# A change to a kernel

A Trainium2 kernel in raw Bass. Each change is traced through the code before it is run; then its result is given, and at the end why.

## The inputs

From the reference program:

~~~python
kernel_name = 'mk_sandwich_d2_jaxref_r4_b7c72c'
~~~

The reference program's inputs, by name, type and shape:

~~~text
L0_attn_x: float32 [8, 512, 512]
L0_ffn_factors: float32 [8, 512, 512]
L0_ffn_bias: float32 [512]
L1_attn_norm_scale: float32 [512]
L1_attn_split_scale: float32 [512]
L1_attn_Wq: float32 [512, 512]
L1_attn_Wk: float32 [128, 512]
L1_attn_Wv: float32 [128, 512]
L1_attn_Wo: float32 [512, 512]
L1_ffn_gate_w: float32 [1408, 512]
L1_ffn_up_w: float32 [1408, 512]
L1_ffn_down_w: float32 [512, 1408]
L1_ffn_gate_s: float32 [1408]
L1_ffn_up_s: float32 [1408]
L1_ffn_down_s: float32 [512]
~~~

## The kernel

This version passes the check below. Parts that the changes do not touch are left out, as marked.

~~~python
from contextlib import ExitStack
import concourse.bass as bass
from concourse import mybir
P = 128
B = 8
N = 512
T = N // P
HEADS = 8
GROUPS = 2
DH = 64
HPG = HEADS // GROUPS
INTER = 1408
# ... lines 13 to 26 left out
def rows_of(dram, b):
    if isinstance(b, int):
        return dram[b, :, :].rearrange("(t p) n -> p t n", p=P)
    return dram[bass.ds(b, 1), :, :].rearrange("a (t p) n -> p (a t) n", p=P)
# ... lines 31 to 34 left out
        last = nc.tensor.matmul(out, lhsT, rhs, start=(n == 0), stop=(n == len(pairs) - 1))
# ... lines 36 to 56 left out
def row_scales(nc, s, pool, mv, ve, rs, shift, exponent, step, at):
    nc.gpsimd.tensor_scalar(ve, mv[:, :, 1], EPS, None, ALU.add)
    nc.gpsimd.tensor_scalar(shift, mv[:, :, 0], -1.0, None, ALU.mult).then_inc(step, 1)
    pool.wait_ge(step, at + 1)
    nc.gpsimd.tensor_tensor(rs, ve, exponent, ALU.pow).then_inc(step, 1)
    pool.wait_ge(step, at + 2)
    return nc.gpsimd.tensor_tensor(shift, shift, rs, ALU.mult)
class FirstNorm:
    def __init__(self, nc, s, stack, name):
        def sb(what, shape):
            return stack.enter_context(nc.sbuf_tensor(f"{name}_{what}", shape, F32, side="right"))
        def sem(what):
            return s.stack.enter_context(nc.semaphore(f"{name}_{what}"))
        self.bn, self.mv = sb("bn", [P, T, 6]), sb("mv", [P, T, 2])
        self.ve, self.rs, self.shift = sb("ve", [P, T]), sb("rs", [P, T]), sb("shift", [P, T])
        self.own_bn, self.stats = sem("own_bn"), sem("stats")
        self.pool_step, self.scales = sem("pool_step"), sem("scales")
    def statistics(self, nc, dve, tiles):
        for t in range(T):
            last = nc.vector.bn_stats(self.bn[:, t, :], tiles[t])
        last.then_inc(self.own_bn, 1)
        dve.wait_ge(self.own_bn, 1)
        for t in range(T):
            last = nc.vector.bn_aggr(self.mv[:, t, :], self.bn[:, t, :])
        last.then_inc(self.stats, 1)
    def row_scales(self, nc, s, pool):
        pool.wait_ge(self.stats, 1)
        row_scales(nc, s, pool, self.mv, self.ve[:, :], self.rs[:, :], self.shift[:, :],
                   s.minus_half[:, :], self.pool_step, 0).then_inc(self.scales, 1)
def column_attention(nc, s, x_in, factors, following):
    with ExitStack() as ctx:
        def sb(name, shape, dt=F32):
            return ctx.enter_context(nc.sbuf_tensor(name, shape, dt))
        def sem(name):
            return s.stack.enter_context(nc.semaphore("a0_" + name))
# ... lines 92 to 101 left out
        bn = sb("bn", [P, T, 6])
        mv = sb("mv", [P, T, 2])
# ... lines 104 to 117 left out
        x_loaded = [sem("x_loaded0"), sem("x_loaded1")]
        factor_loaded, factor_used = sem("factor_loaded"), sem("factor_used")
        own_bn, stats = sem("own_bn"), sem("stats")
        pool_step, scales = sem("pool_step"), sem("scales")
# ... lines 122 to 127 left out
        ctx_normed, added = sem("ctx_normed"), sem("added")
# ... lines 129 to 131 left out
        def _(sp):
            def load_x(b, p):
                dst = s.x[:, b * T:(b + 1) * T, :] if isinstance(b, int) else s.x[:, bass.ds(b * T, T), :]
                sp.dma_start(dst, rows_of(x_in, b)).then_inc(x_loaded[p], 16)
            load_x(0, 0)
            def load(b, p, first, last):
                if not last:
                    sp.wait_ge(x_loaded[p], (b - p) * 8 + 16)
                    load_x(b + 1, 1 - p)
                if first:
                    sp.dma_start(s.factor_sum[:, :, :], rows_of(factors, b)).then_inc(factor_loaded, 16)
                else:
                    sp.wait_ge(factor_loaded, b * 16)
                    sp.wait_ge(factor_used, b)
                    sp.dma_start(factor[:, :, :], rows_of(factors, b)).then_inc(factor_loaded, 16)
            over_batches(sp, load)
        @block.gpsimd
        def _(pool):
            pool.sem_inc(added, 2)
            def scales_of(b):
                wait_alone(pool, s, stats, b + 1)
                row_scales(nc, s, pool, mv, ve[:, :], rs[:, :], shift[:, :], s.minus_half[:, :],
                           pool_step, b * 2).then_inc(scales, 1)
# ... lines 155 to 162 left out
            def output_scales(b):
                wait_alone(pool, s, ostats, b + 1)
                row_scales(nc, s, pool, omv, ove[:, :], ors[:, :], oshift[:, :], s.minus_half[:, :],
                           opool, b * 2).then_inc(oscales, 1)
            def add(b, t):
                pool.wait_ge(ctx_normed, b * T + t + 1 + T)
                x = tile_of(s.x, b * T + t)
                nc.gpsimd.tensor_tensor(x, x, normed[:, t % 2, :], ALU.add).then_inc(added, 1)
# ... lines 171 to 179 left out
                        scales_of(b + 1)
                    if before == 2:
                        add(b - 2, t)
                if not last:
                    for t in range(T):
                        lo_of(b + 1, 1 - p, t)
            over_batches_two_behind(pool, body)
# ... lines 187 to 194 stand in the diff
            def exp(b, p, t):
                act.wait_ge(max_ready, b * T + t + 1)
                if not (isinstance(b, int) and b == 0):
                    act.wait_ge(turn_ready, b * 8 - 4 + t + 1 )
                nc.scalar.activation(prob[:, t, :], score[t % 2][:, :], ACT.Exp,
                                     bias=neg_max[:, p * T + t:p * T + t + 1], scale=1.0,
                                     accum_out=row_sum[:, p * T + t:p * T + t + 1]).then_inc(exp_ready, 1)
# ... lines 202 to 207 left out
            def norm(b, t):
# ... lines 209 to 212 left out
                else:
                    act.wait_ge(added, b * T + t + 1)
                nc.scalar.activation(normed[:, t % 2, :], context[t][:, :], ACT.Identity,
                                     bias=oshift[:, t:t + 1], scale=ors[:, t:t + 1]).then_inc(ctx_normed, 1)
# ... lines 217 to 229 left out
        def _(dve):
            def stats_of(b, p):
                n = b // 2 if isinstance(b, int) else None
                dve.wait_ge(x_loaded[p], (b - p) * 8 + 16)
                for t in range(T):
                    last = nc.vector.bn_stats(bn[:, t, :], tile_of(s.x, b * T + t))
                last.then_inc(own_bn, 1)
                wait_alone(dve, s, own_bn, b + 1)
                for t in range(T):
                    last = nc.vector.bn_aggr(mv[:, t, :], bn[:, t, :])
                last.then_inc(stats, 1)
            def normalised(b, p, tiles):
                if tiles[0] == 0:
                    dve.wait_ge(scales, b + 1)
                for t in tiles:
                    nc.vector.tensor_scalar(xn[:, p, t, :], tile_of(s.x, b * T + t), mv[:, t, 0:1],
# ... lines 246 to 264 left out
            def output_stats(b, t):
                dve.wait_ge(ctx_ready, (b + 1) * T + t + 1)
                last = nc.vector.bn_stats(obn[:, t, :], context[t][:, :])
                if t == T - 1:
                    last.then_inc(own_obn, 1)
                    wait_alone(dve, s, own_obn, b + 1)
                    for t in range(T):
                        last = nc.vector.bn_aggr(omv[:, t, :], obn[:, t, :])
                    last.then_inc(ostats, 1)
            stats_of(0, 0)
            normalised(0, 0, range(T))
            hi_of_xn(0, 0)
            def body(b, p, first, last):
                for t in range(T):
                    maximum(b, p, t)
                    lo_of(b, p, t)
                    if t == 0 and not last:
                        stats_of(b + 1, 1 - p)
# ... lines 283 to 289 left out
                                                ALU.add).then_inc(factor_used, 1)
                    if t >= 2 and not last:
                        normalised(b + 1, 1 - p, (0, 1) if t == 2 else (2, 3))
                    inverse(b, p, t)
                if not last:
                    hi_of_xn(b + 1, 1 - p)
                for t in range(T):
                    if not first:
# ... lines 298 to 307 stand in the diff
                nc.vector.tensor_tensor(x, x, normed[:, t % 2, :], ALU.add).then_inc(last_added, 1)
        @block.tensor
        def _(pe):
            def scores(b, p, t, first):
                if t == 0:
                    pe.wait_ge(xh_ready, (b + 1) * T)
                    pe.wait_ge(xl_ready, (b + 1) * T)
                if not (first and t < 2):
# ... lines 316 to 320 left out
            def turn(b, p, g, first):
# ... lines 322 to 327 left out
                for k in range(T):
                    at = slice(k * P, (k + 1) * P)
                    src = xn[:, p, g, at] if g < T else prob[:, g - T, at]
                    last = nc.tensor.transpose(turned[g % 2][:, at], src, s.identity[:, :])
# ... lines 332 to 342 left out
                for t in range(T):
                    scores(b, p, t, first)
                    turn(b, p, t, first)
                for t in range(T):
                    if not first:
                        contexts(b - 1, 1 - p, t)
                    turn(b, p, T + t, first)
# ... lines 350 to 356 stand in the diff
        def sem(name):
            return s.stack.enter_context(nc.semaphore("f0_" + name))
        mh = sb("mh", [P, T, N], F32R)
        ml = sb("ml", [P, T, N], F32R)
        bias_rows = sb("bias_rows", [P, N])
        xn = sb("xn2", [P, 2, T, N])
        xth = sb("xth2", [P, 2, T, N], F32R)
# ... lines 364 to 366 left out
        bn, mv, ve, rs, shift = norm_in.bn, norm_in.mv, norm_in.ve, norm_in.rs, norm_in.shift
# ... lines 368 to 372 left out
        turned = [ctx.enter_context(nc.psum_tensor(f"turned2_{i}", [P, N], F32)) for i in range(2)]
        mix = [ctx.enter_context(nc.psum_tensor(f"mix{i}", [P, N], F32)) for i in range(T)]
        bias_loaded, weights = sem("bias_loaded"), sem("weights")
        own_bn, stats, pool_step, scales = norm_in.own_bn, norm_in.stats, norm_in.pool_step, norm_in.scales
        xn_ready, turn_ready, hi_ready, lo_ready = (
            sem("xn_ready"), sem("turn_ready"), sem("hi_ready"), sem("lo_ready"))
        mix_ready, mixed_ready, own_obn, ostats, opool, oscales = (
            sem("mix_ready"), sem("mixed_ready"), sem("own_obn"), sem("ostats"), sem("opool"), sem("oscales"))
        normed_ready, added = sem("normed_ready"), sem("added")
        last_added = sem("last_added")
        first_stored, stored = sem("first_stored"), sem("stored")
        s.mixed_stored = stored
        block = ctx.enter_context(nc.Block())
        @block.sync
        def _(sp):
            sp.dma_start(bias_rows[:, :], bias.partition_broadcast(P)).then_inc(bias_loaded, 16)
            fetch(sp, "start")
            def store(b, p, first, last):
                if last:
                    sp.wait_ge(first_stored, 16)
                    fetch(sp, "stored")
                    sp.wait_ge(last_added, T)
                else:
                    sp.wait_ge(added, (b + 1) * T + 2)
                src = s.x[:, b * T:(b + 1) * T, :] if isinstance(b, int) else s.x[:, bass.ds(b * T, T), :]
                sp.dma_start(rows_of(x_out, b), src).then_inc(first_stored if first else stored, 16)
            over_batches(sp, store)
        @block.gpsimd
        def _(pool):
            pool.sem_inc(added, 2)
            def scales_of(b):
                if not (isinstance(b, int) and b == 0):
                    pool.wait_ge(xn_ready, b * T)
                wait_alone(pool, s, stats, b + 1)
                row_scales(nc, s, pool, mv, ve[:, :], rs[:, :], shift[:, :], s.minus_half[:, :],
                           pool_step, b * 2).then_inc(scales, 1)
            def output_scales(b):
                wait_alone(pool, s, ostats, b + 1)
                row_scales(nc, s, pool, omv, ove[:, :], ors[:, :], oshift[:, :], s.minus_half[:, :],
                           opool, b * 2).then_inc(oscales, 1)
            def add(b, t):
                pool.wait_ge(normed_ready, b * T + t + 1 + T)
                x = tile_of(s.x, b * T + t)
                nc.gpsimd.tensor_tensor(x, x, normed[:, t % 2, :], ALU.add).then_inc(added, 1)
# ... lines 417 to 432 left out
        def _(act):
            act.sem_inc(normed_ready, T)
            def normalised(b, p):
                act.wait_ge(scales, b + 1)
                if not (isinstance(b, int) and b < 2):
                    act.wait_ge(turn_ready, (b - 1) * T)
                for t in range(T):
                    nc.scalar.activation(xn[:, p, t, :], tile_of(s.x, b * T + t), ACT.Identity,
                                         bias=shift[:, t:t + 1], scale=rs[:, t:t + 1]).then_inc(xn_ready, 1)
# ... lines 442 to 447 left out
            def norm(b, t):
# ... lines 449 to 452 left out
                else:
                    act.wait_ge(added, b * T + t + 1)
                nc.scalar.activation(normed[:, t % 2, :], mixed[:, t, :], ACT.Identity,
                                     bias=oshift[:, t:t + 1], scale=ors[:, t:t + 1]).then_inc(normed_ready, 1)
# ... lines 457 to 471 left out
        def _(dve):
            def tile_stats(b, t):
                if t == 0 and not (isinstance(b, int) and b == 0):
                    dve.wait_ge(stats, b)
                tile = nc.vector.bn_stats(bn[:, t, :], tile_of(s.x, b * T + t))
                if t == T - 1:
                    tile.then_inc(own_bn, 1)
            def stats_of(b):
                if not (isinstance(b, int) and b == 0):
                    dve.wait_ge(scales, b)
                wait_alone(dve, s, own_bn, b + 1)
                for t in range(T):
                    last = nc.vector.bn_aggr(mv[:, t, :], bn[:, t, :])
                last.then_inc(stats, 1)
# ... lines 486 to 502 left out
            def output_stats(b):
                wait_alone(dve, s, own_obn, b + 1)
                for t in range(T):
                    last = nc.vector.bn_aggr(omv[:, t, :], obn[:, t, :])
                last.then_inc(ostats, 1)
            dve.sem_inc(mixed_ready, T)
            def body(b, p, first, last):
                for t in range(T):
                    lo_of(b, p, t)
                    if t < 2 and not last:
                        tile_stats(b + 1, 2 * t)
                        tile_stats(b + 1, 2 * t + 1)
                        if t == 1:
                            stats_of(b + 1)
                    if not first:
                        mixed_of(b - 1, t)
                        tile_output_stats(b - 1, t)
                if first:
                    dve.wait_ge(weights, 1)
                    nc.vector.tensor_tensor(ml[:, :, :], s.factor_sum[:, :, :], mh[:, :, :].bitcast(F32),
                                            ALU.subtract).then_inc(weights, 1)
# ... lines 524 to 529 stand in the diff
            output_stats(B - 1)
            for t in range(T):
                dve.wait_ge(normed_ready, B * T + t + 1)
                x = tile_of(s.x, (B - 1) * T + t)
                nc.vector.tensor_tensor(x, x, normed[:, t % 2, :], ALU.add).then_inc(last_added, 1)
        @block.tensor
        def _(pe):
            def turn(b, p, t, first):
# ... lines 538 to 562 left out
def prepare(nc, s):
    s.identity = s.stack.enter_context(nc.sbuf_tensor("identity", [P, P], F32))
    s.minus_half = s.stack.enter_context(nc.sbuf_tensor("minus_half", [P, T], F32))
    s.minus_one = s.stack.enter_context(nc.sbuf_tensor("minus_one", [P, T], F32))
    s.eps_rms = s.stack.enter_context(nc.sbuf_tensor("eps_rms", [P, T], F32))
    s.plus_half = s.stack.enter_context(nc.sbuf_tensor("plus_half", [P, T], F32))
    s.waits_passed = s.stack.enter_context(nc.semaphore("waits_passed"))
    zeroed = s.stack.enter_context(nc.semaphore("identity_zeroed"))
# ... lines 571 to 618 left out
SHARES, END = side_schedule()
AHEAD = sum(name[0] in "hkv" or name == "q0" for name in NAMES)
WO = [END[f"wo{t}"] for t in range(T)]
RESIDUAL = [at - 1 for at in WO]
NORM = [WO[-1] + 4 + t for t in range(T)]
# ... lines 624 to 643 left out
    return not drain and (not last or name in ("q1", "q2", "q3"))
def attention_fetch(nc, s, stack, norm_scale, split_scale, wq_t, wk_t, wv_t, wo_t, x_in):
    def sb(name, shape):
        return stack.enter_context(nc.sbuf_tensor("g_" + name, shape, F32, side="right"))
# ... lines 648 to 651 left out
    s.w_loaded = s.stack.enter_context(nc.semaphore("a1_w_loaded"))
    s.x_first_loaded = s.stack.enter_context(nc.semaphore("a1_x_first_loaded"))
    def fetch(sp, when):
        if when == "start":
            for dst, src in ((s.prob[:, :, :], wq_t), (s.total[:, :, :], wo_t),
                             (blocks_of(s.out_sum[:, 0, :]), wk_t), (blocks_of(s.out_sum[:, 1, :]), wv_t)):
                sp.dma_start(dst, src.rearrange("(k p) n -> p k n", p=P)).then_inc(s.w_loaded, 16)
            for dst, src in ((s.feature[:, 0, :], norm_scale), (s.feature[:, 1, :], split_scale)):
                sp.dma_start(dst, src).then_inc(s.w_loaded, 16)
# ... lines 661 to 667 stand in the diff
        def sem(name):
            return s.stack.enter_context(nc.semaphore("a1_" + name))
        def bank(name):
            return ctx.enter_context(nc.psum_tensor("g_" + name, [P, N], F32))
        KV = GROUPS * DH
        wqh, wql = sb("wqh", [P, T, N], F32R), sb("wql", [P, T, N], F32R)
        wkh, wkl = sb("wkh", [P, T, KV], F32R), sb("wkl", [P, T, KV], F32R)
# ... lines 675 to 677 left out
        hth, htl = sb("hth", [P, T, N], F32R), sb("htl", [P, T, N], F32R)
        res = sb("res", [P, T, N])
        h = sb("h", [P, 2, N])
        q = sb("q", [P, HEADS, N], F32R)
        kh, kl = sb("kh", [P, 2, GROUPS, N], F32R), sb("kl", [P, 2, GROUPS, N], F32R)
        v = sb("v", [P, 2, T, GROUPS, 2 * DH], F32R)
        pth, ptl = sb("pth", [P, 2, T, N], F32R), sb("ptl", [P, 2, T, N], F32R)
# ... lines 685 to 691 stand in the diff
        rms, inv_rms = sb("rms", [P, T]), sb("inv_rms", [P, T])
        hs, hshift = sb("hs", [P, T]), sb("hshift", [P, T])
        obn, omv = sb("obn", [P, T, 6]), sb("omv", [P, T, 2])
        ove, ors, oshift = sb("ove", [P, T]), sb("ors", [P, T]), sb("oshift", [P, T])
        neg_max, row_sum, inv_sum = sb("neg_max", [P, 4]), sb("row_sum", [P, 4]), sb("inv_sum", [P, 4])
        score = [bank("score0"), bank("score1")]
        turned = [bank("turned0"), bank("turned1")]
        output = [bank("output0"), bank("output1")]
        side = [bank("side0"), bank("side1")]
        scaled, w_hi, w_lo = sem("scaled"), sem("w_hi"), sem("w_lo")
        scaled_step = sem("scaled_step")
# ... lines 703 to 709 stand in the diff
        inv_ready, prob_ready = sem("inv_ready"), sem("prob_ready")
        turn_ready, hi_ready, lo_ready = sem("turn_ready"), sem("hi_ready"), sem("lo_ready")
        out_ready, part_ready, sum_ready = sem("out_ready"), sem("part_ready"), sem("sum_ready")
        oh_ready, ol_ready, k_repeated = sem("oh_ready"), sem("ol_ready"), sem("k_repeated")
        xn_ready, total_ready = sem("xn_ready"), sem("total_ready")
        ostats, opool, oscales = sem("ostats"), sem("opool"), sem("oscales")
        normed_ready, added = sem("normed_ready"), sem("added")
# ... lines 717 to 721 left out
        def _(sp):
            def store(b):
                if isinstance(b, int) and b == B - 1:
                    sp.wait_ge(last_added, T)
                else:
                    sp.wait_ge(added, (b + 2) * T)
                sp.dma_start(rows_of(x_out, b), res[:, :, :]).then_inc(stored, 16)
            def body(b, p, first, last):
                if not last:
                    if not first:
                        sp.wait_ge(h_ready, b * T)
                        sp.wait_ge(x_loaded[1 - p], (b + 1 - (1 - p)) * 8)
                    sp.dma_start(x[:, 1 - p, :, :], rows_of(x_in, b + 1)).then_inc(x_loaded[1 - p], 16)
                if not first:
                    sp.wait_ge(stored, b * 16)
                    sp.dma_start(res[:, :, :], rows_of(x_in, b - 1)).then_inc(res_loaded, 16)
                    if last:
                        sp.wait_ge(h_ready, B * T)
                        fetch(sp)
                    store(b - 1)
            sp.sem_inc(stored, 16)
            sp.wait_ge(s.mixed_stored, (B - 1) * 16)
            over_batches(sp, body)
            sp.wait_ge(stored, B * 16)
            sp.dma_start(res[:, :, :], rows_of(x_in, B - 1)).then_inc(res_loaded, 16)
            store(B - 1)
        @block.gpsimd
        def _(pool):
            pool.sem_inc(added, T)
            pool.sem_inc(ol_ready, T)
            def scales_of(b, p, part):
                at = b * 6
                if part == 0:
# ... lines 755 to 759 left out
                    wait_alone(pool, s, stats, b + 1)
                    nc.gpsimd.tensor_scalar(var[:, 0, :], mv[:, :, 1], EPS, None, ALU.add)
                    nc.gpsimd.tensor_copy(var[:, 1, :], mv[:, :, 1])
                    nc.gpsimd.tensor_scalar(shift[:, :], mv[:, :, 0], -1.0, None, ALU.mult).then_inc(pool_step, 1)
                    pool.wait_ge(pool_step, at + 1)
                    nc.gpsimd.tensor_tensor(power[:, :, :], var[:, :, :], exponents[:, :, :],
                                            ALU.pow).then_inc(pool_step, 1)
                    pool.wait_ge(pool_step, at + 2)
                    nc.gpsimd.tensor_tensor(shift[:, :], shift[:, :], power[:, 0, :], ALU.mult)
                elif part == 1:
                    nc.gpsimd.tensor_tensor(rms[:, :], power[:, 1, :], power[:, 0, :], ALU.mult).then_inc(pool_step, 1)
                    pool.wait_ge(pool_step, at + 3)
                    nc.gpsimd.tensor_tensor(rms[:, :], rms[:, :], s.eps_rms[:, :], ALU.add).then_inc(pool_step, 1)
                    pool.wait_ge(pool_step, at + 4)
                    nc.gpsimd.tensor_tensor(inv_rms[:, :], rms[:, :], s.minus_one[:, :],
                                            ALU.pow).then_inc(pool_step, 1)
                    pool.wait_ge(pool_step, at + 5)
                    nc.gpsimd.tensor_tensor(hs[:, :], power[:, 0, :], inv_rms[:, :], ALU.mult).then_inc(pool_step, 1)
                    nc.gpsimd.tensor_tensor(hshift[:, :], shift[:, :], inv_rms[:, :],
                                            ALU.mult).then_inc(scales, 1)
            def keep_scales(b, p):
                if not isinstance(b, int) or b > 1:
                    pool.wait_ge(xn_ready, (b - 1) * T)
                wait_alone(pool, s, scales, b + 1)
# ... lines 784 to 801 left out
            def output_scales(b):
                wait_alone(pool, s, ostats, b + 1)
                row_scales(nc, s, pool, omv, ove[:, :], ors[:, :], oshift[:, :], s.minus_half[:, :],
                           opool, b * 2).then_inc(oscales, 1)
            def add(b, t):
                pool.wait_ge(normed_ready, b * T + t + 1)
                nc.gpsimd.tensor_tensor(res[:, t, :], res[:, t, :], total[:, t, :],
                                        ALU.add).then_inc(added, 1)
# ... lines 810 to 817 left out
            def step(b, p, u, first, last, drain):
# ... lines 819 to 828 left out
                if u == WO[-1] + 2 and not first:
# ... lines 830 to 832 left out
                if not last and not drain:
                    if u in SCALES:
                        scales_of(b + 1, 1 - p, SCALES.index(u))
                    if u == WO[-1] + 1:
                        keep_scales(b + 1, 1 - p)
            def body(b, p, first, last):
                for u in range(UNITS):
# ... lines 840 to 847 stand in the diff
                if t == 0:
                    act.wait_ge(scales, b + 1)
                nc.scalar.activation(h[:, t % 2, :], x[:, p, t, :], ACT.Identity, bias=hshift[:, t:t + 1],
                                     scale=hs[:, t:t + 1]).then_inc(h_ready, 1)
            def hi_of(b, p, name):
                act.wait_ge(side_ready, side_use(b, name) + 1)
                src = side[side_at(name)]
                if name[0] == "h":
                    t = int(name[1])
                    last = nc.scalar.copy(hth[:, :, t * P:(t + 1) * P], blocks_of(src[:, :]))
                elif name[0] == "q":
                    m = int(name[1])
                    for e, half in enumerate(HALF):
                        last = nc.scalar.copy(q[half, 2 * m + e, :], src[half, :])
                elif name == "k":
                    for g in range(GROUPS):
                        for half in HALF:
                            last = nc.scalar.copy(kh[half, 1 - p, g, :], src[HALF[g], :])
                else:
                    last = nc.scalar.copy(v[:, 1 - p, :, :, 0:DH],
                                          src[:, :].rearrange("p (t g d) -> p t g d", t=T, g=GROUPS))
# ... lines 869 to 874 left out
            def exp(g, u, first):
# ... lines 876 to 879 left out
                nc.scalar.activation(prob[:, at, :], score[u % 2][:, :], ACT.Exp, bias=neg_max[:, at:at + 1],
# ... lines 881 to 883 left out
                nc.scalar.copy(v_lo_part[:, hd % 2, :], output[hd % 2][HALF[1], :]).then_inc(part_ready, 1)
            def norm(b, t):
                if t == 0:
                    act.wait_ge(oscales, b + 1)
                nc.scalar.activation(total[:, t, :], total[:, t, :], ACT.Identity,
                                     bias=oshift[:, t:t + 1], scale=ors[:, t:t + 1]).then_inc(normed_ready, 1)
            raw_k, raw_v = blocks_of(out_sum[:, 0, :]), blocks_of(out_sum[:, 1, :])
# ... lines 891 to 896 stand in the diff
                hi_of(-1, 1, f"h{t}")
                if t < 2:
                    h_of(0, 0, t + 2)
            act.wait_ge(scaled, 2)
            nc.scalar.copy(wqh[:, :, :], prob[:, :, :]).then_inc(w_hi, 1)
            hi_of(-1, 1, "k")
            nc.scalar.copy(woh[:, :, :], total[:, :, :]).then_inc(w_hi, 1)
# ... lines 904 to 937 left out
        def _(dve):
            def stats_of(b, p, t):
                if t == 0:
                    dve.wait_ge(x_loaded[p], (b - p) * 8 + 16)
                    if not is_first(b):
                        dve.wait_ge(stats, b)
                last = nc.vector.bn_stats(bn[:, t, :], x[:, p, t, :])
                if t == T - 1:
                    last.then_inc(own_bn, 1)
                    if not is_first(b):
                        dve.wait_ge(scales, b)
                    wait_alone(dve, s, own_bn, b + 1)
                    for t in range(T):
                        last = nc.vector.bn_aggr(mv[:, t, :], bn[:, t, :])
                    last.then_inc(stats, 1)
            def lo_of(b, p, name):
                dve.wait_ge(side_hi, side_split(b, name))
                src = side[side_at(name)]
                if name[0] == "h":
                    cols = slice(int(name[1]) * P, (int(name[1]) + 1) * P)
                    last = nc.vector.tensor_tensor(htl[:, :, cols], blocks_of(src[:, :]),
                                                   hth[:, :, cols].bitcast(F32), ALU.subtract)
                elif name[0] == "q":
                    m = int(name[1])
                    for e, half in enumerate(HALF):
                        last = nc.vector.tensor_tensor(q[HALF[1 - e], 2 * m + e, :], src[half, :],
                                                       q[half, 2 * m + e, :].bitcast(F32), ALU.subtract)
                elif name == "k":
                    for g in range(GROUPS):
                        last = nc.vector.tensor_tensor(kl[HALF[g], 1 - p, g, :], src[HALF[g], :],
                                                       kh[HALF[g], 1 - p, g, :].bitcast(F32), ALU.subtract)
                else:
                    last = nc.vector.tensor_tensor(v[:, 1 - p, :, :, DH:],
                                                   src[:, :].rearrange("p (t g d) -> p t g d", t=T, g=GROUPS),
                                                   v[:, 1 - p, :, :, 0:DH].bitcast(F32), ALU.subtract)
                last.then_inc(side_free, 1)
            def total_of(b, use, t):
                dve.wait_ge(side_ready, use + 1)
                dve.wait_ge(xn_ready, b * T + t + 1)
                dve.wait_ge(added, b * T + t + 1)
# ... lines 978 to 987 left out
                dve.wait_ge(part_ready, b * HEADS + hd + 1)
                m = hd // 2
                if hd % 2 == 0 and not (is_first(b) and hd >= 0):
                    dve.wait_ge(ol_ready, b * T + m + 1)
                nc.vector.tensor_tensor(out_sum[HALF[hd % 2], m % T, :], output[hd % 2][HALF[0], :],
                                        v_lo_part[:, hd % 2, :], ALU.add).then_inc(sum_ready, 1)
            def hi_of_output(b, m):
# ... lines 995 to 1002 stand in the diff
            dve.wait_ge(scaled_step, 1)
            raw_k, raw_v = blocks_of(out_sum[:, 0, :]), blocks_of(out_sum[:, 1, :])
            for k in range(T):
                for w in (raw_k, raw_v):
                    last = nc.vector.tensor_scalar(w[:, k, :], w[:, k, :], feature[:, 2, k:k + 1], None, ALU.mult)
            last.then_inc(scaled, 1)
            for k in range(T):
# ... lines 1010 to 1023 left out
            def step(b, p, u, first, last, drain):
# ... lines 1025 to 1053 left out
                        hi_of_output(b, m)
                    if at - UNITS == u and not first:
                        hi_of_output(b - 1, m)
                for t, at in enumerate(STATS):
                    if at == u and not last and not drain:
                        stats_of(b + 1, 1 - p, t)
            def body(b, p, first, last):
                for u in range(UNITS):
# ... lines 1062 to 1070 stand in the diff
        @block.tensor
        def _(pe):
            def side_bank(use):
                if not (isinstance(use, int) and use < 2):
                    pe.wait_ge(side_free, use - 1)
            def turn_h(b, use, t):
                side_bank(use)
                pe.wait_ge(h_ready, b * T + t + 1)
# ... lines 1079 to 1160 left out
            for u in range(WO[-1] + 1):
# ... lines 1162 to 1167 left out
def ffn_fetch(nc, s, gate_t, up_t, down_t, x_in):
    s.ffn_x_loaded = s.stack.enter_context(nc.semaphore("f1_x_first_loaded"))
    s.ffn_raw_loaded = s.stack.enter_context(nc.semaphore("f1_raw_first_loaded"))
    def fetch(sp):
        sp.dma_start(s.x_pair[:, 0, :, :], rows_of(x_in, 0)).then_inc(s.ffn_x_loaded, 16)
        for j, src in enumerate((gate_t, up_t, down_t)):
            sp.dma_start(s.x_pair[:, 1, j, :], src[0, :, :]).then_inc(s.ffn_raw_loaded, 16)
    return fetch
def gated_ffn(nc, s, gate_t, up_t, down_t, gate_s, up_s, down_s, x_in, out, norm_in):
    with ExitStack() as ctx:
        def sb(name, shape, dt=F32):
            return ctx.enter_context(nc.sbuf_tensor("f_" + name, shape, dt))
        def sem(name):
            return s.stack.enter_context(nc.semaphore("f1_" + name))
        def bank(name):
            return ctx.enter_context(nc.psum_tensor("f_" + name, [P, N], F32))
# ... lines 1184 to 1195 left out
        bn, mv, ve, rs, shift = norm_in.bn, norm_in.mv, norm_in.ve, norm_in.rs, norm_in.shift
# ... lines 1197 to 1203 left out
        x_loaded, stored = [s.ffn_x_loaded, sem("x_loaded1")], sem("stored")
        own_bn, stats, pool_step, scales = norm_in.own_bn, norm_in.stats, norm_in.pool_step, norm_in.scales
# ... lines 1206 to 1211 left out
        normed, added = sem("normed"), sem("added")
# ... lines 1213 to 1218 left out
        def _(sp):
            sp.wait_ge(s.attended_stored, (B + 1) * 16)
            for dst, src in ((inner_scale[:, 0, :], gate_s), (inner_scale[:, 1, :], up_s),
                             (down_scale[:, :], down_s.partition_broadcast(P))):
                sp.dma_start(dst, src).then_inc(scale_loaded, 16)
            for i in range(1, IT):
                if i >= 2:
                    sp.wait_ge(wl_ready, i - 1)
                for j, src in enumerate((gate_t, up_t, down_t)):
                    sp.dma_start(raw[i % 2][:, j, :], src[i, :, :]).then_inc(raw_loaded[i % 2], 16)
            sp.wait_ge(wl_ready, IT)
            sp.dma_start(x[:, 1, :, :], rows_of(x_in, 1)).then_inc(x_loaded[1], 16)
            sp.wait_ge(lo_step, 2)
            sp.dma_start(lo_row[:, :], lo_column[:, :]).then_inc(lo_turned, 16)
            def store(b, p):
                sp.wait_ge(added, (b + 2) * T)
                sp.dma_start(rows_of(out, b), x[:, p, :, :]).then_inc(stored, 16)
            def body(b, p, first, last):
                if not first:
                    store(b - 1, 1 - p)
                if not last and not first:
                    sp.wait_ge(stored, b * 16)
                    sp.dma_start(x[:, 1 - p, :, :], rows_of(x_in, b + 1)).then_inc(x_loaded[1 - p], 16)
            over_batches(sp, body)
            for t in range(T):
                sp.wait_ge(last_added, t + 1)
                sp.dma_start(out[B - 1, t * P:(t + 1) * P, :], x[:, (B - 1) % 2, t, :]).then_inc(stored, 16)
            sp.wait_ge(stored, (B - 1 + T) * 16)
        @block.gpsimd
        def _(pool):
            def scales_of(b):
                if not is_first(b):
                    pool.wait_ge(xn_ready, b * T)
                wait_alone(pool, s, stats, b + 1)
                row_scales(nc, s, pool, mv, ve[:, :], rs[:, :], shift[:, :], s.minus_half[:, :],
                           pool_step, b * 2).then_inc(scales, 1)
# ... lines 1255 to 1258 left out
            def output_scales(b):
                wait_alone(pool, s, ostats, b + 1)
                row_scales(nc, s, pool, omv, ove[:, :], ors[:, :], oshift[:, :], s.minus_half[:, :],
                           opool, b * 2).then_inc(oscales, 1)
            def add(b, p, t):
                pool.wait_ge(normed, b * T + t + 1)
                nc.gpsimd.tensor_tensor(x[:, p, t, :], x[:, p, t, :], y[:, t, :], ALU.add).then_inc(added, 1)
            pool.sem_inc(added, T)
# ... lines 1267 to 1281 left out
        def _(act):
            def normalised(b, p):
                act.wait_ge(scales, b + 1)
                if not is_first(b):
                    act.wait_ge(turn_ready, b * T)
                for t in range(T):
                    nc.scalar.activation(xn[:, t, :], x[:, p, t, :], ACT.Identity, bias=shift[:, t:t + 1],
# ... lines 1289 to 1302 left out
            def norm(b, t):
                if t == 0:
                    act.wait_ge(oscales, b + 1)
                nc.scalar.activation(y[:, t, :], y[:, t, :], ACT.Identity, bias=oshift[:, t:t + 1],
# ... lines 1307 to 1327 left out
        def _(dve):
            def stats_of(b, p):
                dve.wait_ge(x_loaded[p], (b - p) * 8 + 16)
                if not is_first(b):
                    dve.wait_ge(stats, b)
                for t in range(T):
                    last = nc.vector.bn_stats(bn[:, t, :], x[:, p, t, :])
                last.then_inc(own_bn, 1)
                if not is_first(b):
                    dve.wait_ge(scales, b)
                wait_alone(dve, s, own_bn, b + 1)
                for t in range(T):
                    last = nc.vector.bn_aggr(mv[:, t, :], bn[:, t, :])
                last.then_inc(stats, 1)
# ... lines 1342 to 1359 left out
            def y_of(b, t):
                dve.wait_ge(down_used, (b + 1) * IT)
                dve.wait_ge(added, b * T + t + 1)
                nc.vector.tensor_tensor(y[:, t, :], down[t][:, :], down_scale[:, :], ALU.mult).then_inc(y_ready, 1)
            def output_stats(b):
                for t in range(T):
                    dve.wait_ge(y_ready, b * T + t + 1)
                    last = nc.vector.bn_stats(obn[:, t, :], y[:, t, :])
                last.then_inc(own_obn, 1)
                wait_alone(dve, s, own_obn, b + 1)
                for t in range(T):
                    last = nc.vector.bn_aggr(omv[:, t, :], obn[:, t, :])
                last.then_inc(ostats, 1)
# ... lines 1373 to 1375 left out
            def body(b, p, first, last):
                for i in range(IT):
# ... lines 1378 to 1393 left out
                    if i == 0 and not first:
                        output_stats(b - 1)
                    if i == (IT - 1 if first else 8) and not last:
                        stats_of(b + 1, 1 - p)
# ... lines 1398 to 1409 left out
            output_stats(B - 1)
# ... lines 1411 to 1475 left out
def four_blocks(nc, x_in, factors, bias, norm_scale, split_scale, wq_t, wk_t, wv_t, wo_t,
                gate_t, up_t, down_t, gate_s, up_s, down_s, out):
    x_mixed = nc.dram_tensor("x_mixed", [B, N, N], F32).ap()
    x_attended = nc.dram_tensor("x_attended", [B, N, N], F32).ap()
    with ExitStack() as stack:
        s = Shared()
        s.stack = stack
        prepare(nc, s)
        started = stack.enter_context(ExitStack())
        with ExitStack() as resident:
# ... lines 1486 to 1498 stand in the diff
           L1_attn_Wq, L1_attn_Wk, L1_attn_Wv, L1_attn_Wo,
           L1_ffn_gate_w, L1_ffn_up_w, L1_ffn_down_w, L1_ffn_gate_s, L1_ffn_up_s, L1_ffn_down_s):
    import numpy as np
    import concourse.bacc as bacc
    from concourse.bass_utils import run_bass_kernel_spmd
    def per_partition(v):
        return v.reshape(-1, P).T
    def inner_tiles(w):
        return w.reshape(IT, P, T, P).transpose(0, 3, 2, 1).reshape(IT, P, N)
    arrays = {
        "x": L0_attn_x, "factors": L0_ffn_factors, "bias": L0_ffn_bias,
# ... lines 1510 to 1522 left out
~~~

## The check

Each version is built for the chip and then run in the instruction-level simulator with its race detector on. The run must end, and the outputs must be finite and agree with the reference within bounds. A version can fail by a data race, a semaphore race, a deadlock, NaN or inf, wrong values, a read of memory that it has not written, or a refusal by the build. The simulator fills memory that was never written with NaN and refuses most reads of bytes that still belong to an earlier tile.

## Change 1, to the kernel above

~~~diff
--- before.py
+++ after.py
@@ -187,8 +187,8 @@
             output_scales(B - 2)
             for t in range(T):
                 add(B - 2, t)
+            following.row_scales(nc, s, pool)
             output_scales(B - 1)
-            following.row_scales(nc, s, pool)
         @block.scalar
         def _(act):
             act.sem_inc(ctx_normed, T)
@@ -298,10 +298,10 @@
                         output_stats(b - 1, t)
                     lo_of(b, p, T + t)
             over_batches(dve, body)
-            for t in range(T):
-                output_stats(B - 1, t)
             dve.wait_ge(added, T + 2)
             following.statistics(nc, dve, [s.x[:, t, :] for t in range(T)])
+            for t in range(T):
+                output_stats(B - 1, t)
             for t in range(T):
                 dve.wait_ge(ctx_normed, B * T + t + 1)
                 x = tile_of(s.x, (B - 1) * T + t)
@@ -350,7 +350,7 @@
             over_batches(pe, body)
             for t in range(T):
                 contexts(B - 1, (B - 1) % 2, t)
-def linear_map(nc, s, bias, x_out, fetch, norm_in):
+def linear_map(nc, s, bias, x_out, fetch, norm_in, following):
     with ExitStack() as ctx:
         def sb(name, shape, dt=F32):
             return ctx.enter_context(nc.sbuf_tensor(name, shape, dt))
@@ -524,6 +524,8 @@
                 if not first:
                     output_stats(b - 1)
             over_batches(dve, body)
+            dve.wait_ge(added, T + 2)
+            following.statistics(nc, dve, [s.x[:, t, :] for t in range(T)])
             for t in range(T):
                 mixed_of(B - 1, t)
                 tile_output_stats(B - 1, t)
@@ -661,7 +663,7 @@
         else:
             sp.dma_start(s.x_pair[:, 0, :, :], rows_of(x_in, 0)).then_inc(s.x_first_loaded, 16)
     return fetch
-def grouped_attention(nc, s, x_in, x_out, fetch, following):
+def grouped_attention(nc, s, x_in, x_out, fetch, norm_in, following):
     with ExitStack() as ctx:
         def sb(name, shape, dt=F32):
             return ctx.enter_context(nc.sbuf_tensor("g_" + name, shape, dt))
@@ -685,7 +687,7 @@
         v_lo_part = sb("v_lo_part", [DH, 2, N])
         oh, ol = sb("oh", [P, T, N], F32R), sb("ol", [P, T, N], F32R)
         xn = sb("xn", [P, 2, N])
-        bn, mv = sb("bn", [P, T, 6]), sb("mv", [P, T, 2])
+        bn, mv = norm_in.bn, norm_in.mv
         var, power, exponents = sb("var", [P, 2, T]), sb("power", [P, 2, T]), sb("exponents", [P, 2, T])
         shift = sb("shift", [P, T])
         kept = sb("kept", [P, 2, 2, T])
@@ -703,7 +705,7 @@
         x_loaded = [s.x_first_loaded, sem("x_loaded1")]
         res_loaded, stored = sem("res_loaded"), sem("stored")
         s.attended_stored = stored
-        own_bn, stats, pool_step, scales = sem("own_bn"), sem("stats"), sem("pool_step"), sem("scales")
+        own_bn, stats, pool_step, scales = norm_in.own_bn, norm_in.stats, sem("pool_step"), sem("scales")
         h_ready, kept_ready, exponents_set = sem("h_ready"), sem("kept_ready"), sem("exponents_set")
         side_ready, side_hi, side_free = sem("side_ready"), sem("side_hi"), sem("side_free")
         scored, max_ready, exp_ready = sem("scored"), sem("max_ready"), sem("exp_ready")
@@ -840,8 +842,9 @@
                     step(b, p, u, first, last, False)
             over_batches(pool, body)
             for u in range(WO[-1] + 3):
+                if u == WO[1]:
+                    following.row_scales(nc, s, pool)
                 step(B, 0, u, False, True, True)
-            following.row_scales(nc, s, pool)
         @block.scalar
         def _(act):
             def h_of(b, p, t):
@@ -891,6 +894,7 @@
             act.wait_ge(scaled, 1)
             nc.scalar.copy(wkh[:, :, :], raw_k)
             nc.scalar.copy(wvh[:, :, :], raw_v).then_inc(w_hi, 1)
+            act.wait_ge(x_loaded[0], 16)
             h_of(0, 0, 0)
             h_of(0, 0, 1)
             for t in range(T):
@@ -995,8 +999,6 @@
                 dve.wait_ge(sum_ready, b * HEADS + 2 * m + 2)
                 nc.vector.tensor_copy(oh[:, m, :], out_sum[:, m, :]).then_inc(oh_ready, 1)
             dve.sem_inc(total_ready, 2)
-            for t in range(T):
-                stats_of(0, 0, t)
             dve.wait_ge(s.w_loaded, 6 * 16)
             nc.vector.tensor_tensor(feature[:, 2, :], feature[:, 0, :], feature[:, 1, :],
                                     ALU.mult).then_inc(scaled_step, 1)
@@ -1062,9 +1064,10 @@
                     step(b, p, u, first, last, False)
             over_batches(dve, body)
             for u in range(WO[-1] + 2):
+                if u == WO[0]:
+                    dve.wait_ge(s.ffn_x_loaded, 16)
+                    following.statistics(nc, dve, [x[:, 0, t, :] for t in range(T)])
                 step(B, 0, u, False, True, True)
-            dve.wait_ge(s.ffn_x_loaded, 16)
-            following.statistics(nc, dve, [x[:, 0, t, :] for t in range(T)])
             for t in range(T):
                 dve.wait_ge(normed_ready, (B - 1) * T + t + 1)
                 nc.vector.tensor_tensor(res[:, t, :], res[:, t, :], total[:, t, :], ALU.add).then_inc(last_added, 1)
@@ -1486,13 +1489,14 @@
             s.x = resident.enter_context(nc.sbuf_tensor("x_resident", [P, B * T, N], F32))
             s.factor_sum = resident.enter_context(nc.sbuf_tensor("factor_sum", [P, T, N], F32))
             mix_norm = FirstNorm(nc, s, stack, "f0_norm")
+            attention_norm = FirstNorm(nc, s, stack, "a1_norm")
             ffn_norm = FirstNorm(nc, s, stack, "f1_norm")
             column_attention(nc, s, x_in, factors, mix_norm)
             s.x_pair = stack.enter_context(nc.sbuf_tensor("x_pair", [P, 2, T, N], F32, side="right"))
             attention_start = attention_fetch(nc, s, started, norm_scale, split_scale, wq_t, wk_t, wv_t, wo_t, x_mixed)
-            linear_map(nc, s, bias, x_mixed, attention_start, mix_norm)
+            linear_map(nc, s, bias, x_mixed, attention_start, mix_norm, attention_norm)
         ffn_start = ffn_fetch(nc, s, gate_t, up_t, down_t, x_attended)
-        grouped_attention(nc, s, x_mixed, x_attended, ffn_start, ffn_norm)
+        grouped_attention(nc, s, x_mixed, x_attended, ffn_start, attention_norm, ffn_norm)
         started.close()
         gated_ffn(nc, s, gate_t, up_t, down_t, gate_s, up_s, down_s, x_attended, out, ffn_norm)
 def kernel(L0_attn_x, L0_ffn_factors, L0_ffn_bias, L1_attn_norm_scale, L1_attn_split_scale,
~~~

### Trace

1. Hunks in order.
 - Column Pool: `following.row_scales` goes ahead of `output_scales(B - 1)`.
 - Column DVE: `following.statistics` goes ahead of the last `output_stats`.
 - `linear_map` gains `following`; its DVE waits `added` at T + 2, then writes the next norm's `bn`, `mv`, `own_bn`, `stats`.
 - `grouped_attention` takes `bn`, `mv`, `own_bn`, `stats` from `norm_in`; `pool_step` and `scales` stay local.
 - Attention Pool: `row_scales` moves into the drain at `u == WO[1]`.
 - ACT: new `act.wait_ge(x_loaded[0], 16)` before `h_of(0, 0, 0)`.
 - DVE: `stats_of(0, 0, t)` removed; the FFN statistics move into the drain at `u == WO[0]`.
 - `four_blocks`: a third `FirstNorm`, new arguments.

2. Column swap. Is batch 0 final when DVE reads it? `pool.sem_inc(added, 2)` plus four `add(0, t)` gives 6 = T + 2, and those adds precede `add(B - 2, t)` by six batches. Pool order is now `output_scales(6)`, `add(6, 0..3)`, `row_scales`, `output_scales(7)`. DVE order is body 7, statistics, `output_stats(7, t)`. Could Pool block DVE? Pool's wait for `stats` 1 needs DVE past its wait for `added` 6, and that needs only early adds. `output_scales(7)` needs `ostats` 8, produced after the statistics without help from Pool's work at or after `row_scales`. ACT's norm of batch 7 waits for `oscales` 8, behind both. No cycle forms.

3. Do the swapped pieces share scratch? `following` owns its `bn, mv, ve, rs, shift` and its own `own_bn, stats, pool_step, scales`; the output side uses `obn, omv, ove, ors, oshift` and `opool`. Only `s.minus_half` is common, and it is only read.

4. `linear_map` statistics. They read `s.x[:, t, :]`, t = 0..3. The batch 0 writers in this block are `add(0, t)` through `tile_of(s.x, b * T + t)`, giving tiles 0..3. `added` starts at 2 and reaches 6 at the fourth add. Pool alone increments it; the same engine's later increments only raise it. The SP store of batch 0 reads the same bytes, and two reads do not conflict. The DVE tail writes `x` only at `(B - 1) * T + t`, tiles 28..31.

5. Does the new wait in `linear_map` close a cycle? DVE sits after body 7. `add(0, ·)` needs `oscales` 1, which needs `ostats` 1; DVE produced that in body 1 by `output_stats(b - 1)`. Nothing DVE issues later is needed.

6. Is it the same data as the removed `stats_of(0, 0, t)` read? That call read `x[:, 0, t, :]`, filled from `rows_of(x_in, 0)` with `x_in` = `x_mixed`. `store` writes `x_mixed` row 0 from `s.x[:, 0:T, :]`, in the layout "p t n" both ways, fp32 throughout. Statistics of `s.x` tiles 0..3 are therefore equal.

7. Counts carried into attention. `statistics` raises `own_bn` by 1 and `stats` by 1, exactly what the removed call did for b = 0. Pool's `scales_of(0, ...)` waits for `stats` 1 and reads `mv` as filled. `stats_of(1, 1, t)` waits for `x_loaded[1]` at (1 - 1) * 8 + 16 = 16, for `stats` 1, then `scales` 1 before rewriting `mv`, then `own_bn` 2. A middle batch, b = 4: `x_loaded[0]` 48, `stats` 4, `scales` 4, `own_bn` 5. Last, b = 7: `own_bn` 8. The sequence has no gap. These semaphores live on `s.stack`, as those of `mix_norm` do, so the count crosses the block.

8. Waits that left with the removed block: `dve.wait_ge(x_loaded[0], 16)`. It used to order the x DMA before ACT's `h_of(0, 0, ·)` through `stats` and `scales`. Without it, would ACT read `x[:, 0]` before the data lands? The added ACT wait for `x_loaded[0]` 16 stands directly before `h_of(0, 0, 0)`, and later tiles follow on the same queue. The Trainium skill's DMA page says that the full 16 means all data landed, so 16 is the right threshold for this single DMA.

9. Can another increment meet that ACT wait? The next on `x_loaded[0]` is SP's load at b = 1, behind `h_ready` 4 and `x_loaded[0]` (2 - 0) * 8 = 16. `h_ready` 4 comes after ACT has passed the wait. The same `h_ready` wait protects the bytes of batch 0 from the DMA of batch 2; the DVE reader of those bytes is gone.

10. Attention drain, DVE. At `u == WO[0]` it waits for `s.ffn_x_loaded` 16. SP at b = 7 waits for `stored` 112, meaning 16 preset plus stores 0..5, then for `h_ready` 32, then calls `fetch(sp)` before `store(6)`. `store(5)` waits for `added` 28, meaning 4 preset plus batches 0..5. Those adds depend on outputs of batch 5, far before the drain of batch 7. `h_ready` 32 comes from the prefetch of batch 7. DVE work at or after `WO[0]` in the drain is needed by neither, so the wait is met. `x_attended` row 0 is among the stored rows.

11. Is `x[:, 0]` safe from that fetch? Its former contents were batch 6, whose `h_of` reads fall below `h_ready` 28, and whose statistics precede its scales. The new read waits for the full 16.

12. Drain, Pool at `WO[1]`. It waits for FFN `stats` 1, given by DVE before its step `WO[0]`. Could DVE need a Pool step at or after `WO[1]` to reach `WO[0]`? The printed Pool work in the drain from there is `output_scales` at `WO[-1] + 2`, later than `WO[0]`. The `ol` splits feed the first output projection; their exact units are in lines 819 to 828, left out. Pool runs all steps through `WO[1] - 1` before it waits, at least those through `WO[0]`, so DVE has what an unlagged schedule gives it. `output_scales(7)` at `WO[-1] + 2` follows.

13. `wait_alone` is left out; its sequence of calls changes only in that DVE's b = 0 call in attention becomes the plain wait inside `statistics`. No printed line shows a counter depending on it.

14. Space and names. One `FirstNorm` is 96 + 32 + 16 + 16 + 16 = 176 bytes per partition on the right side, less 128 for the removed `bn` and `mv` in attention. The full total has left-out buffers and cannot be formed; attention is large, yet its growth is 48 bytes before padding. Semaphores: four new, two removed; two new ones stay unused. The name prefix `a1_norm_` meets no printed name. `FirstNorm.stats` and `own_bn` match what `grouped_attention` reads.

15. Weighing: the riskiest new access is ACT's read of `x[:, 0]`, closed by `act.wait_ge(x_loaded[0], 16)`; next is `mv` of batch 0 coming from the previous block, closed by the carried `stats` 1. The residual doubt is the left-out step schedule, `wait_alone` and the space. The forecast is that the version passes.

Verdict before the run: it passes the check (chance of passing: 87 in 100).

### Result

The version failed with a data race.

~~~text
RaceCondition: Single-core race (core 0)
WRITE(g_wkh) without proper synchronization with prior op READ(x_resident) that updates f0_stored to 32, but this WRITE only waited on f0_stored >= 0. The prior op is SDMA packets on HWDGE queue of SP (qSPDynamicHW) engines 0,1,2,3,4,5,6,7,8,9,10,11,12,13,14,15 (#25 on engine 0).
Prior Instruction I-2101 :  SP DMACopy out=[dt.float32@x_mixed_set:R[SP_tmp_2093][[512, 128], [65536, 4], [1, 512]], R64[SP_bcreg1_lo:SP_bcreg1_hi]] in=[dt.float32@x_resident_set:R[SP_tmp_2099][[16384, 128], [512, 4], [1, 512]], R64[SP_bcreg1_lo:SP_bcreg1_hi]] queue=qSPDynamicHW mode=Copy oob_is_err=True cce_op=AluOpType.bypass single_packet=False ant_dge_precooked=True  update:S[f0_stored]+=16
Current Instruction I-4183 : ACT TensorCopy wait:S[a1_scaled]>=1 out=[dt.float32r@g_wkh_set:[[512, 128], [1, 512]]] in=[dt.float32@g_out_sum_set:[[2048, 128], [1, 512]]] 
~~~

## Trying a fix

The message names an SP store in `linear_map` that takes `f0_stored` to 32. Batch 0 counts on `first_stored`, so 32 is batch 2. ACT's `wkh` copy, behind `a1_scaled` 1 only, overwrites the freed `x_resident`.

`wqh` and `wql` take 16 KiB, so `wkh` starts where tiles 8 to 11 stood. SP's later wait for `mixed_stored` does not hold ACT.

Formerly DVE's `stats_of(0, 0, 0)` waited for `x_loaded[0]` 16 before `scaled`. That load is queued behind stores 0 to 6, on the same rings, so its writes follow their reads. Deleting the loop removed this order; the new ACT wait follows both copies.

The order must return before the first weight write. Waiting on DVE covers its own writes and, through `scaled`, ACT's `wkh` and `wvh`.

~~~diff
--- before.py
+++ after.py
@@ -1000,4 +1000,5 @@
                 nc.vector.tensor_copy(oh[:, m, :], out_sum[:, m, :]).then_inc(oh_ready, 1)
             dve.sem_inc(total_ready, 2)
+            dve.wait_ge(x_loaded[0], 16)
             dve.wait_ge(s.w_loaded, 6 * 16)
             nc.vector.tensor_tensor(feature[:, 2, :], feature[:, 0, :], feature[:, 1, :],
~~~

DVE's wait restores the old order before `scaled`, without restoring the statistics. The load was issued in `linear_map`, so no cycle forms. SP waits for `x_loaded[0]` 16 before its next load there, so that increment follows the counted ones. No space is added. Pool no longer inherits this order through `stats`, but its printed scratch is allocated after `res`, likely past `x_resident`. The moved drain work is the remaining doubt; passing is likely. Chance of passing: 85 in 100.

The patched version passed the check.

The run confirms that restoring the DVE wait cures the race; the patched version was not run on a chip. It gives up the overlap of DVE's weight scaling with the x load; the moved statistics stay. ACT's own wait for `x_loaded[0]` is now redundant behind `scaled`, a line that could go. That Pool's scratch lies past `x_resident` was inferred from the printed allocation order, and no hunk was tested alone. The load's count covers stores 0 to 6 only. Store 7 is issued after the load; in the printed lines SP's wait for `s.mixed_stored`, which counts store 7, stands ahead of SP's first load into `res`.

## Why change 1 failed

Memory released by one stage may be rewritten by a compute engine only behind a wait that covers the HWDGE DMA still reading it, directly or through other ordered work. The Trainium skill's DMA page says that, on one engine and queue, a later descriptor's completion means earlier ones have finished reading. Before the change, the x load's full count gave DVE, then ACT, that proof.

On a chip nothing printed guarantees the read has ended, though batch 2's store was issued long before. Harm is unclear and not run.

The trace in hindsight. Step 8 went wrong. It took the removed DVE wait to order only the x load before `h_of(0, 0, ·)`, and closed on the new ACT wait "directly before" it. It assumed the wait had no other dependants.

The same wait stood ahead of `scaled_step` and of the weight scalings. `resident` closing before `grouped_attention`, and `s.mixed_stored` being waited for, in the printed lines, on SP alone, would have shown that new tensors could overlay `x_resident` while its stores were still reading.

Step 14 treated the allocation only as a matter of size and names, never asking whose old bytes the tensors take. Step 15 carried the error on: it ranked ACT's read of `x[:, 0]` as the riskiest access, left out the first weight writes, and forecast a pass. Step 12 says DVE has what it needs because Pool ran the earlier steps; the printed lines do not prove that, though the patched version keeps that order and passed. The numbers in steps 7, 10 and 14 hold on recount.

To carry over. When a wait on a DMA is removed or moved to another engine, list every later access that it ordered, including first writes into memory released by an earlier stage. A later load on the same queue may have been the only proof that earlier stores had finished reading.
